# A change to a kernel

A Trainium2 kernel in Tile for eight cores. Each change is traced through the code before it is run; then its result is given, and at the end why.

## The inputs

From the reference program:

~~~python
kernel_name = 'mk_xattn_seq_d1_seqx_r4_30b351'
~~~

The reference program's inputs, by name, type and shape, before any split over the cores:

~~~text
x: bfloat16 [128, 128, 320]
ctx_2048: bfloat16 [128, 128, 512]
L0_xattn_to_q_w: bfloat16 [320, 320]
L0_xattn_to_k_w: bfloat16 [512, 320]
L0_xattn_to_v_w: bfloat16 [512, 320]
L0_xattn_to_k_object_w: bfloat16 [512, 320]
L0_xattn_to_v_object_w: bfloat16 [512, 320]
L0_xattn_to_k_others_w: bfloat16 [512, 320]
L0_xattn_to_v_others_w: bfloat16 [512, 320]
L0_xattn_to_k_ip_w: bfloat16 [512, 320]
L0_xattn_to_v_ip_w: bfloat16 [512, 320]
L0_xattn_to_out_w: bfloat16 [320, 320]
L0_xattn_to_out_b: bfloat16 [320]
~~~

## The kernel

This version passes the check below.

~~~python
import itertools
from concourse import mybir, bass
from concourse.libnrt import get_dma_mask_from_physical, logical_to_physical_core_id, PhysicalAddress
from concourse.masks import make_identity
P = 128
BF = mybir.dt.bfloat16
F32 = mybir.dt.float32
AF = mybir.ActivationFunctionType
ALU = mybir.AluOpType
AX = mybir.AxisListType
NB, S, C, CA, H, D = 16, 128, 320, 512, 20, 16
SEGS = [(0, 77), (77, 81), (81, 85), (85, 128)]
PFX = "L0_xattn_to_"
WK = ["k_w", "k_object_w", "k_others_w", "k_ip_w"]
WV = ["v_w", "v_object_w", "v_others_w", "v_ip_w"]
NCHUNK = 8
PER = NB // NCHUNK
NLAND = 4
SEND, STORE = 17, 21
PE_SUM = 6
TR, OP, LATE = 13, 15, 8
PTB = (3, 3, 3)
MANUAL = {mybir.EngineType.SP, mybir.EngineType.Pool}
def input_shard_spec():
    return {}
def kernel(tc, ins, outs):
    nc = tc.nc
    x, ctx = ins["x"], ins["ctx_2048"]
    out = outs[0]
    ov = out.rearrange("b q c -> q b c")
    w = {k[len(PFX):]: v for k, v in ins.items() if k.startswith(PFX)}
    NG = NB // 4
    with (
        tc.sbuf_pool(name="const", bufs=1) as const,
        tc.sbuf_pool(name="big", bufs=1) as big,
        tc.sbuf_pool(name="work", bufs=2) as work,
        tc.psum_pool(name="ps", bufs=2) as ps,
    ):
        wq = const.tile([P, 6, C], BF, name="wq")
        wkv = [const.tile([P, 4, 2 * C], BF, name=f"wkv{s}") for s in range(4)]
        wo = const.tile([P, 3, C], BF, name="wo")
        bias = const.tile([P, C], BF, name="bias")
        xTs = [big.tile([P, 5, 256], BF, name=f"xT{g}") for g in range(NG)]
        cTs = [big.tile([P, 4, 512], BF, name=f"cT{g}") for g in range(NG)]
        vaug = [big.tile([P, 4, 4, H, D + 1], BF, name=f"vaug{i}") for i in range(2)]
        st = [big.tile([P, 4, H, D + 1], BF, name=f"st{i}") for i in range(2)]
        mine = [big.tile([P, PER, C], BF, name=f"mine{j}") for j in range(NCHUNK)]
        land = [big.tile([P, 7, PER, C], BF, name=f"land{j}") for j in range(NLAND)]
        ident = const.tile([P, P], BF, name="ident")
        mk = const.tile([P, 4], F32, name="mk")
        me = const.tile([P, 1], F32, name="me")
        mo = const.tile([P, 1], F32, name="mo")
        spsum = ps.tile([P, 2, 512], F32, name="s", tag="s")
        pid = nc.sync.partition_id()
        def load_xT(g):
            src = x[bass.ds(pid * NB + 4 * g, 4)].rearrange("b (i t) c -> (b i) (t c)", t=2)
            nc.sync.dma_start_transpose(out=xTs[g][:], in_=src)
        def load_cT(g):
            nc.sync.dma_start_transpose(out=cTs[g][:], in_=ctx[bass.ds(pid * NB + 4 * g, 4)].rearrange("b s c -> (b s) c"))
        def load_xn(g):
            xn = work.tile([P, 4, C], BF, name="xn")
            nc.sync.dma_start(out=xn[:], in_=x[bass.ds(pid * NB + 4 * g, 4)].rearrange("b q c -> q b c"))
            return xn
        def load_k(eng, s):
            eng.dma_start(out=wkv[s][:, :, 0:C], in_=w[WK[s]].rearrange("(k p) c -> p k c", p=P))
        def load_v(eng, s):
            eng.dma_start(out=wkv[s][:, :, C:2 * C], in_=w[WV[s]].rearrange("(k p) c -> p k c", p=P))
        qw, ow = w["q_w"], w["out_w"]
        nc.scalar.dma_start(out=wq[:, 0:2, :], in_=qw[0:256].rearrange("(k p) c -> p k c", p=P))
        nc.scalar.dma_start(out=wq[0:64, 2, :], in_=qw[256:320])
        nc.scalar.dma_start(out=wq[64:128, 3, :], in_=qw[0:64])
        nc.scalar.dma_start(out=wq[:, 4:6, :], in_=qw[64:320].rearrange("(k p) c -> p k c", p=P))
        load_k(nc.scalar, 0)
        load_xT(0)
        load_cT(0)
        for i in (3, 1, 2):
            load_k(nc.sync, i)
        for i in (0, 3, 1, 2):
            load_v(nc.sync, i)
        load_xT(1)
        load_cT(1)
        nc.sync.dma_start(out=wo[:, 0:2, :], in_=ow[0:256].rearrange("(k p) c -> p k c", p=P))
        nc.sync.dma_start(out=wo[0:64, 2, :], in_=ow[256:320])
        nc.sync.dma_start(out=wo[64:128, 2, :], in_=ow[256:320])
        nc.sync.dma_start(out=bias[:], in_=w["out_b"][:].unsqueeze(0).to_broadcast([P, C]))
        junk = const.tile([P, 512], BF, name="junk")
        nc.gpsimd.memset(junk[:], 0.0)
        nc.vector.memset(wq[64:128, 2, :], 0.0)
        nc.vector.memset(wq[0:64, 3, :], 0.0)
        nc.gpsimd.memset(mk[:], 1.0)
        nc.gpsimd.affine_select(out=mk[:], in_=mk[:], pattern=[[-32, 4]], compare_op=ALU.is_ge, fill=0.0, base=0, channel_multiplier=1)
        nc.gpsimd.affine_select(out=mk[:], in_=mk[:], pattern=[[32, 4]], compare_op=ALU.is_ge, fill=0.0, base=15, channel_multiplier=-1)
        nc.vector.tensor_reduce(out=me[:], in_=mk[:], axis=AX.X, op=ALU.add)
        nc.vector.tensor_scalar(mo[:], me[:], -1.0, 1.0, ALU.mult, ALU.add)
        make_identity(nc, ident[:])
        nc.vector.memset(vaug[0][:], 0.0)
        nc.vector.memset(st[0][:, :, :, D:D + 1], 1.0)
        nc.vector.memset(st[1][:, :, :, D:D + 1], 1.0)
        nc.gpsimd.memset(vaug[1][:], 0.0)
        def misc(shape, dt=F32):
            return ps.tile(shape, dt, name="m", tag="m")
        def proj(g, zs):
            xT, cT = xTs[g], cTs[g]
            if g not in res:
                q = work.tile([P, 5, 256], BF, name="q")
                ke = work.tile([P, 5, 256], BF, name="ke")
                ko = work.tile([P, 5, 256], BF, name="ko")
                kr = work.tile([P, 3, 512], BF, name="kr")
                res[g] = (q, ke, ko, vaug[g % 2], kr)
            q, ke, ko, va, kr = res[g]
            s1 = st[g % 2]
            nz = len(zs)
            nb, z0 = 2 * nz, zs[0]
            bsl = slice(z0, 4, 3 - nz)
            csl = slice(128 * z0, 128 * (z0 + nz))
            ks = {0: [(0, 0), (1, 1), (2, 2)], 1: [(3, 2), (4, 3), (5, 4)]}
            cv = cT[:].rearrange("p k (b s) -> p k b s", b=4)
            xv = xT[:].rearrange("p k (b i) -> p k b i", b=4)
            def kvproj(col):
                pk = misc([P, nb, 128])
                for s, (a, b) in enumerate(SEGS):
                    for k in range(4):
                        nc.tensor.matmul(pk[:, :, a:b], lhsT=wkv[s][:, k, col:col + 128], rhs=cv[:, k, bsl, a:b],
                                         start=k == 0, stop=k == 3)
                return pk
            def kvhalf(pk, i, col):
                for s, (a, b) in enumerate(SEGS):
                    for k in range(4):
                        for n in range(2):
                            nc.tensor.matmul(pk[64 * n:64 * n + 64, i, :, a:b], lhsT=wkv[s][:, k, col:col + 64],
                                             rhs=cv[:, k, 2 * n + z0:2 * n + z0 + nz, a:b], start=k == 0, stop=k == 3)
            for m in range(2):
                pq = misc([P, 2, nb, 64])
                for par in range(2):
                    for n, (kw, kx) in enumerate(ks[par]):
                        nc.tensor.matmul(pq[:, par], lhsT=wq[:, kw, m * 128:m * 128 + 128], rhs=xv[:, kx, bsl, :], start=n == 0, stop=n == 2)
                qv = q[:, 2 * m:2 * m + 2, csl].rearrange("p n (b i t) -> p t (n b) i", b=nz, t=2) if nz == 2 else \
                    q[:, 2 * m:2 * m + 2, csl].rearrange("p n (i t) -> p t n i", t=2)
                nc.scalar.copy(qv, pq[:])
                yield
            pq = misc([P, 2, nz, 64])
            for par in range(2):
                for n, (kw, kx) in enumerate(ks[par]):
                    for h in range(2):
                        nc.tensor.matmul(pq[64 * h:64 * h + 64, par], lhsT=wq[:, kw, 256:320],
                                         rhs=xv[:, kx, 2 * h + z0:2 * h + z0 + nz, :], start=n == 0, stop=n == 2)
            nc.scalar.copy(q[:, 4, csl].rearrange("p (b i t) -> p t b i", b=nz, t=2), pq[:])
            yield
            for m in range(2):
                pk = kvproj(128 * m)
                pv_ = pk[:].rearrange("p (n b) s -> p n (b s)", n=2)
                nc.scalar.activation(ke[:, 2 * m:2 * m + 2, csl], pv_, AF.Copy, scale=me[:])
                nc.vector.tensor_scalar(ko[:, 2 * m:2 * m + 2, csl], pv_, mo[:], None, ALU.mult)
                yield
            pk = misc([P, 2, nz, 128])
            kvhalf(pk, 0, 256)
            kvhalf(pk, 1, C)
            pf = pk[:].rearrange("p i b s -> p i (b s)")
            nc.scalar.activation(ke[:, 4, csl], pf[:, 0], AF.Copy, scale=me[:])
            nc.vector.tensor_scalar(ko[:, 4, csl], pf[:, 0], mo[:], None, ALU.mult)
            nc.scalar.copy(kr[:, 0, csl], pf[:, 1])
            yield
            for m in range(2):
                pk = kvproj(384 + 128 * m)
                nc.scalar.copy(kr[:, 1 + m, :].rearrange("p (n c) -> p n c", n=2)[:, :, csl], pk[:].rearrange("p (n b) s -> p n (b s)", n=2))
                yield
            for z in zs:
                tv = misc([P, 5, 128], BF)
                nc.tensor.transpose(tv[:, 0], kr[:, 0, z * 128:z * 128 + 128], ident[:])
                for n in range(2):
                    c0 = (2 * n + z) * 128
                    for m in range(2):
                        nc.tensor.transpose(tv[:, 1 + 2 * n + m], kr[:, 1 + m, c0:c0 + 128], ident[:])
                nc.vector.tensor_copy(s1[:, z:4:2, 0:4, 0:D], tv[:, 0].rearrange("p (b h d) -> p b h d", b=2, d=D))
                nc.vector.tensor_copy(s1[:, z:4:2, 4:H, 0:D], tv[:, 1:5].rearrange("p (b m) (h d) -> p b (m h) d", b=2, d=D))
                if z == zs[-1]:
                    for s, (lo, hi) in enumerate(SEGS):
                        nc.sync.dma_start(out=va[lo:hi, bsl, s], in_=s1[lo:hi, bsl])
                yield
        res, pts, xbs, ots, ons, tps = {}, {}, {}, {}, {}, {}
        def s_unit(t, u):
            g, p, n = t // 4, t // 2, t % 2
            z = p % 2
            b = z + 2 * n
            q, ke, ko, va, _ = res[g]
            if u == 1:
                return
            us = (2,) if u == 2 else (0, 1)
            w_ = 256 if u == 2 else 512
            sps = {v: ps.tile([P, 2, 512], F32, name="s", tag="s") for v in us}
            c0 = z * 128
            for m in ((2,) if u == 2 else (0, 1)):
                for e, kk in enumerate((ke, ko)):
                    for v in us:
                        for i in range(2):
                            r = 2 * (n if u == 2 else v) + i
                            rr = slice(32 * r, 32 * r + 32)
                            row = 4 if u == 2 else 2 * m + n
                            cc0 = (2 * (m % 2) + e) * 128
                            nc.tensor.matmul(sps[v][:, i, cc0:cc0 + 128], lhsT=kk[rr, row, c0:c0 + 128],
                                             rhs=q[rr, row, c0:c0 + 128], start=True, stop=True, tile_position=(32 * r, 0))
            for v in us:
                pt = work.tile([P, 2, w_], BF, name=f"pt{v}", bufs=PTB[v])
                nc.scalar.activation(pt[:], sps[v][:, :, 0:w_], AF.Exp, scale=0.25)
                pts[t, v] = pt
        def pv(t, gi):
            g, p, n = t // 4, t // 2, t % 2
            b = p % 2 + 2 * n
            va = res[g][3]
            if gi == 0:
                ons[p, n] = (work.tile([P, 4, C], BF, name="on", bufs=4), work.tile([P, 4 * H], F32, name="rl"))
            on, rl = ons[p, n]
            h0, nh = ((0, 7), (7, 7), (14, 6))[gi]
            o = ps.tile([P, 7, 4, D + 1], F32, name="o", tag="o")
            for j in range(nh):
                h = h0 + j
                m, r, e = h // 8, (h % 8) // 2, h % 2
                pt = pts[t, 2 if m == 2 else r // 2]
                cc0 = (2 * (m % 2) + e) * 128
                nc.tensor.matmul(o[:, j], lhsT=pt[:, r % 2, cc0:cc0 + 128], rhs=va[:, b, :, h, :], start=True, stop=True)
            rv = rl[:, 4 * h0:4 * (h0 + nh)].rearrange("p (h s) -> p h s", s=4)
            nc.vector.reciprocal(rv, o[:, 0:nh, :, D])
            nc.vector.tensor_tensor(on[:].rearrange("p s (h d) -> p h s d", d=D)[:, h0:h0 + nh],
                                    o[:, 0:nh, :, 0:D], rv.unsqueeze(3).to_broadcast([P, nh, 4, D]), ALU.mult)
            if gi == 2 and p < PE_SUM:
                t2 = work.tile([P, 2, C], BF, name="t2")
                nc.gpsimd.tensor_tensor(t2[:], on[:, 0:2], on[:, 2:4], ALU.add)
                os_ = work.tile([P, 1, C], BF, name="os", bufs=4)
                nc.gpsimd.tensor_tensor(os_[:, 0], t2[:, 0], t2[:, 1], ALU.add)
                ons[p, n] = (os_, rl)
        def trans(p):
            ot = work.tile([P, 5, 128], BF, name="ot")
            tp = ps.tile([P, 5, 128], BF, name="s", tag="s")
            for n in range(2):
                src = ons[p, n][0]
                for m in range(2):
                    nc.tensor.transpose(tp[:, 2 * n + m], src[:, 0, m * 128:m * 128 + 128], ident[:])
                nc.tensor.transpose(tp[64 * n:64 * n + 64, 4], src[:, 0, 256:320], ident[:])
            nc.vector.tensor_copy(ot[:], tp[:])
            ots[p] = ot
        def trans_sum(p, n):
            if n == 0:
                ots[p] = work.tile([P, 5, 128], BF, name="ot")
            ot, src = ots[p], ons[p, n][0]
            tp = ps.tile([P, 4, 128], F32, name="s", tag="s")
            for m in range(3):
                w_ = 128 if m < 2 else 64
                dst = tp[:, m] if m < 2 else tp[64 * n:64 * n + 64, 2]
                for k in range(4):
                    nc.tensor.matmul(dst, lhsT=src[:, k, m * 128:m * 128 + w_], rhs=ident[:], start=k == 0, stop=k == 3)
            nc.scalar.copy(ot[:, 2 * n:2 * n + 2], tp[:, 0:2])
            nc.scalar.copy(ot[64 * n:64 * n + 64, 4], tp[64 * n:64 * n + 64, 2])
        def oproj(p, ns=(0, 1)):
            g, z = divmod(p, 2)
            ot = ots[p]
            for n in ns:
                po = misc([P, C])
                rr = slice(64 * n, 64 * n + 64)
                nc.tensor.matmul(po[:], lhsT=ot[:, 2 * n], rhs=wo[:, 0], start=True, stop=False)
                nc.tensor.matmul(po[:], lhsT=ot[:, 2 * n + 1], rhs=wo[:, 1], start=False, stop=False)
                nc.tensor.matmul(po[:], lhsT=ot[rr, 4], rhs=wo[rr, 2], start=False, stop=True)
                nc.vector.tensor_tensor(mine[p][:, n], po[:], xbs[g][1][:, z + 2 * n], ALU.add)
        def residual_load(g):
            xbs[g] = (load_xn(g), work.tile([P, 4, C], F32, name="xb"))
        def residual(g, z):
            xn, xb = xbs[g]
            nc.gpsimd.tensor_tensor(xb[:, z:z + 3:2], xn[:, z:z + 3:2], bias[:].unsqueeze(1).to_broadcast([P, 2, C]), ALU.add)
        def obatches(r, j):
            b0 = r * NB + 4 * (j // 2) + j % 2
            return ov[:, b0:b0 + 3:2, :]
        def oothers(j, n):
            return out.rearrange("(r b) q c -> q r b c", r=8)[:, 1:8, 4 * (j // 2) + j % 2 + 2 * n, :]
        ENG = [mybir.EngineType.Pool, mybir.EngineType.SP]
        def send(cc, j, first):
            for arm in tc.SwitchCoreId(ENG, n=256):
                r = arm.logical % 8
                if r == 0:
                    if first:
                        cc.wait_entry_barrier(synchronizes=[])
                    nc.sync.dma_start(out=obatches(0, j), in_=mine[j][:])
                else:
                    ph = logical_to_physical_core_id(arm.logical - r, arm.pa.node_id, trn_type="TRN2")
                    pa = PhysicalAddress.from_phys(ph)
                    mask = get_dma_mask_from_physical(arm.pa.phys, ph)
                    cc.remote_dma(land[j % NLAND][:, r - 1], mine[j][:], remote_sem=cc.sems[j % NLAND],
                                  pid=pa.pnc, routing_id=pa.rid, dma_engine_mask=mask)
        def store(cc, j):
            l = land[j % NLAND]
            for arm in tc.SwitchCoreId(ENG, n=256):
                if arm.logical % 8 == 0:
                    cc.wait_inc(cc.sems[j % NLAND], 80, acquire=[l[:]])
                    for n in range(2):
                        nc.sync.dma_start(out=oothers(j, n), in_=l[:, :, n])
        NP = 2 * NG
        todo = {}
        def at(i, f, *a):
            todo.setdefault(i, []).append((f, a))
        for t in range(NB):
            b = 3 * t
            for u in range(3):
                at(b + u, s_unit, t, u)
                at(b + 3 + u, pv, t, u)
        for p in range(NP):
            b = 6 * p
            at(b + 4, residual, p // 2, p % 2)
            if p < PE_SUM:
                at(b + TR, trans, p)
                at(b + OP, oproj, p)
            else:
                for n in range(2):
                    at(b + 3 * n + LATE, trans_sum, p, n)
                    at(b + 3 * n + LATE + 1, oproj, p, (n,))
        last = max(todo)
        sched = tc.manual_schedule(engines=MANUAL)
        sched.__enter__()
        def warm(n):
            for _ in range(n):
                nc.tensor.matmul(spsum[:, 0, :], lhsT=junk[:, 0:128], rhs=junk[:], start=True, stop=True)
        warm(14)
        for n, _ in enumerate(proj(0, (0,))):
            if n < 3:
                warm(4)
        def gather(cc, j, first):
            late = j >= PE_SUM
            at(6 * j + (LATE + 4 if late else SEND), send, cc, j, first)
            at(6 * j + (LATE + 4 + 2 * (j < NCHUNK - 1) if late else STORE), store, cc, j)
        feed = iter(())
        def run(lo, hi):
            nonlocal feed
            for i in range(lo, hi):
                if i == 0:
                    feed = itertools.chain(proj(0, (1,)), proj(1, (0, 1)))
                if i == 12:
                    feed = proj(2, (0, 1))
                if i in (2, 6):
                    g = 2 + i // 6
                    load_xT(g)
                    load_cT(g)
                    residual_load(g - 2)
                if i == 24:
                    feed = itertools.chain(proj(3, (0,)), proj(3, (1,)))
                if i % 12 == 6 and 12 < i < 12 * NG - 12:
                    residual_load(i // 12 + 1)
                n = {0: 4, 1: 3, 2: 3}.get(i, 1) if i < 12 else 1
                for f, a in todo.get(i, ()):
                    f(*a)
                for _ in range(n):
                    next(feed, None)
        cut = 6 * (NLAND - 1) + STORE + 1
        assert cut <= 6 * NLAND + SEND
        run(0, 12)
        for g in range(NG):
            nc.gpsimd.tensor_copy(land[0][0:1, 0, 0, g:g + 1], xTs[g][0:1, 4, 0:1])
            nc.gpsimd.tensor_copy(land[0][0:1, 0, 1, g:g + 1], cTs[g][0:1, 3, 0:1])
        with tc.collective(replica_groups=[list(range(8))], shared_outs=[l[:] for l in land], sems=NLAND, alternate_barrier_sems=True) as cc:
            for j in range(NLAND):
                gather(cc, j, j == 0)
            run(12, cut)
        with tc.collective(replica_groups=[list(range(8))], shared_outs=[l[:] for l in land], sems=NLAND, alternate_barrier_sems=True) as cc:
            for j in range(NLAND, NCHUNK):
                gather(cc, j, j == NLAND)
            run(cut, last + 1)
        sched.__exit__(None, None, None)
~~~

## The check

Each version is built for the chip and then run in the instruction-level simulator with its race detector on. The run must end, and the outputs must be finite and agree with the reference within bounds. A version can fail by a data race, a semaphore race, a deadlock, NaN or inf, wrong values, a read of memory that it has not written, or a refusal by the build. The simulator fills memory that was never written with NaN and refuses most reads of bytes that still belong to an earlier tile. Tile gives a tile its slot at its first write; tiles of one tag take their slots in the order in which the code first writes them, while other ready work may be reordered; a deadlock over slots is found when the kernel is built.

## Change 1, to the kernel above

~~~diff
--- before.py
+++ after.py
@@ -9,7 +9,8 @@
 ALU = mybir.AluOpType
 AX = mybir.AxisListType
 NB, S, C, CA, H, D = 16, 128, 320, 512, 20, 16
-SEGS = [(0, 77), (77, 81), (81, 85), (85, 128)]
+SEGS = [(0, 0, 77, 0), (3, 85, 128, 77)]
+NK = 120
 PFX = "L0_xattn_to_"
 WK = ["k_w", "k_object_w", "k_others_w", "k_ip_w"]
 WV = ["v_w", "v_object_w", "v_others_w", "v_ip_w"]
@@ -72,6 +73,8 @@
         nc.scalar.dma_start(out=wq[:, 4:6, :], in_=qw[64:320].rearrange("(k p) c -> p k c", p=P))
         load_k(nc.scalar, 0)
         load_xT(0)
+        cs = const.tile([NB, 8, CA], BF, name="cs")
+        nc.sync.dma_start(out=cs[:], in_=ctx[bass.ds(pid * NB, NB), 77:85, :])
         load_cT(0)
         for i in (3, 1, 2):
             load_k(nc.sync, i)
@@ -112,22 +115,27 @@
             nz = len(zs)
             nb, z0 = 2 * nz, zs[0]
             bsl = slice(z0, 4, 3 - nz)
+            zsl = slice(z0, z0 + nz)
             csl = slice(128 * z0, 128 * (z0 + nz))
+            def keys(t, row, a=0, b=NK):
+                if isinstance(row, int):
+                    return t[:, row, 0:256].rearrange("p (z s) -> p z s", z=2)[:, zsl, a:b]
+                return t[:, row, 0:256].rearrange("p n (z s) -> p n z s", z=2)[:, :, zsl, a:b]
             ks = {0: [(0, 0), (1, 1), (2, 2)], 1: [(3, 2), (4, 3), (5, 4)]}
             cv = cT[:].rearrange("p k (b s) -> p k b s", b=4)
             xv = xT[:].rearrange("p k (b i) -> p k b i", b=4)
             def kvproj(col):
                 pk = misc([P, nb, 128])
-                for s, (a, b) in enumerate(SEGS):
+                for s, a, b, o in SEGS:
                     for k in range(4):
-                        nc.tensor.matmul(pk[:, :, a:b], lhsT=wkv[s][:, k, col:col + 128], rhs=cv[:, k, bsl, a:b],
+                        nc.tensor.matmul(pk[:, :, o:o + b - a], lhsT=wkv[s][:, k, col:col + 128], rhs=cv[:, k, bsl, a:b],
                                          start=k == 0, stop=k == 3)
                 return pk
             def kvhalf(pk, i, col):
-                for s, (a, b) in enumerate(SEGS):
+                for s, a, b, o in SEGS:
                     for k in range(4):
                         for n in range(2):
-                            nc.tensor.matmul(pk[64 * n:64 * n + 64, i, :, a:b], lhsT=wkv[s][:, k, col:col + 64],
+                            nc.tensor.matmul(pk[64 * n:64 * n + 64, i, :, o:o + b - a], lhsT=wkv[s][:, k, col:col + 64],
                                              rhs=cv[:, k, 2 * n + z0:2 * n + z0 + nz, a:b], start=k == 0, stop=k == 3)
             for m in range(2):
                 pq = misc([P, 2, nb, 64])
@@ -148,35 +156,77 @@
             yield
             for m in range(2):
                 pk = kvproj(128 * m)
-                pv_ = pk[:].rearrange("p (n b) s -> p n (b s)", n=2)
-                nc.scalar.activation(ke[:, 2 * m:2 * m + 2, csl], pv_, AF.Copy, scale=me[:])
-                nc.vector.tensor_scalar(ko[:, 2 * m:2 * m + 2, csl], pv_, mo[:], None, ALU.mult)
+                pv_ = pk[:, :, 0:NK].rearrange("p (n b) s -> p n b s", n=2)
+                nc.scalar.activation(keys(ke, slice(2 * m, 2 * m + 2)), pv_, AF.Copy, scale=me[:])
+                nc.vector.tensor_scalar(keys(ko, slice(2 * m, 2 * m + 2)), pv_, mo[:], None, ALU.mult)
+                for dst, src in ((ke, kes), (ko, kos)):
+                    nc.gpsimd.tensor_copy(keys(dst, slice(2 * m, 2 * m + 2), NK, P), src[:, m, g, :, zsl, :])
                 yield
             pk = misc([P, 2, nz, 128])
             kvhalf(pk, 0, 256)
             kvhalf(pk, 1, C)
-            pf = pk[:].rearrange("p i b s -> p i (b s)")
-            nc.scalar.activation(ke[:, 4, csl], pf[:, 0], AF.Copy, scale=me[:])
-            nc.vector.tensor_scalar(ko[:, 4, csl], pf[:, 0], mo[:], None, ALU.mult)
-            nc.scalar.copy(kr[:, 0, csl], pf[:, 1])
+            nc.scalar.activation(keys(ke, 4), pk[:, 0, :, 0:NK], AF.Copy, scale=me[:])
+            nc.vector.tensor_scalar(keys(ko, 4), pk[:, 0, :, 0:NK], mo[:], None, ALU.mult)
+            for dst, src in ((ke, kes), (ko, kos)):
+                for n in range(2):
+                    rr = slice(64 * n, 64 * n + 64)
+                    nc.gpsimd.tensor_copy(keys(dst, 4, NK, P)[rr], src[rr, 2, g, n, zsl, :])
+            nc.scalar.copy(keys(kr, 0), pk[:, 1, :, 0:NK])
             yield
             for m in range(2):
                 pk = kvproj(384 + 128 * m)
-                nc.scalar.copy(kr[:, 1 + m, :].rearrange("p (n c) -> p n c", n=2)[:, :, csl], pk[:].rearrange("p (n b) s -> p n (b s)", n=2))
+                nc.scalar.copy(kr[:, 1 + m, :].rearrange("p (n z s) -> p n z s", n=2, z=2)[:, :, zsl, 0:NK],
+                               pk[:, :, 0:NK].rearrange("p (n b) s -> p n b s", n=2))
                 yield
             for z in zs:
                 tv = misc([P, 5, 128], BF)
-                nc.tensor.transpose(tv[:, 0], kr[:, 0, z * 128:z * 128 + 128], ident[:])
+                nc.tensor.transpose(tv[0:NK, 0], kr[:, 0, z * 128:z * 128 + NK], ident[:])
                 for n in range(2):
                     c0 = (2 * n + z) * 128
                     for m in range(2):
-                        nc.tensor.transpose(tv[:, 1 + 2 * n + m], kr[:, 1 + m, c0:c0 + 128], ident[:])
-                nc.vector.tensor_copy(s1[:, z:4:2, 0:4, 0:D], tv[:, 0].rearrange("p (b h d) -> p b h d", b=2, d=D))
-                nc.vector.tensor_copy(s1[:, z:4:2, 4:H, 0:D], tv[:, 1:5].rearrange("p (b m) (h d) -> p b (m h) d", b=2, d=D))
+                        nc.tensor.transpose(tv[0:NK, 1 + 2 * n + m], kr[:, 1 + m, c0:c0 + NK], ident[:])
+                nc.vector.tensor_copy(s1[0:NK, z:4:2, 0:4, 0:D], tv[0:NK, 0].rearrange("p (b h d) -> p b h d", b=2, d=D))
+                nc.vector.tensor_copy(s1[0:NK, z:4:2, 4:H, 0:D], tv[0:NK, 1:5].rearrange("p (b m) (h d) -> p b (m h) d", b=2, d=D))
                 if z == zs[-1]:
-                    for s, (lo, hi) in enumerate(SEGS):
-                        nc.sync.dma_start(out=va[lo:hi, bsl, s], in_=s1[lo:hi, bsl])
+                    if zs[0] == 0:
+                        for s in (1, 2):
+                            nc.sync.dma_start(out=vaug[g % 2][NK + 4 * (s - 1):NK + 4 * s, :, s],
+                                              in_=vdram[:, :, :].rearrange("(s t b) h d -> s t b h d", s=2, t=4)[s - 1, :, 4 * g:4 * g + 4])
+                    for s, a, b, o in SEGS:
+                        nc.sync.dma_start(out=va[o:o + b - a, bsl, s], in_=s1[o:o + b - a, bsl])
                 yield
+        kes = const.tile([P, 3, NG, 2, 2, 8], BF, name="kes")
+        kos = const.tile([P, 3, NG, 2, 2, 8], BF, name="kos")
+        vsp = const.tile([P, H, D + 1], BF, name="vsp")
+        vdram = nc.dram_tensor("vdram", [P, H, D + 1], BF)
+        def specials():
+            csT = const.tile([P, 4, P], BF, name="csT")
+            tc_ = misc([P, 4, 8, NB], BF)
+            for k in range(4):
+                for t in range(8):
+                    nc.tensor.transpose(tc_[:, k, t], cs[:, t, 128 * k:128 * k + 128], ident[0:NB, 0:NB])
+            nc.vector.tensor_copy(csT[:], tc_[:].rearrange("p k t b -> p k (t b)"))
+            yield
+            pk = misc([P, 3, 8, NB])
+            for m in range(3):
+                for i in range(2):
+                    for k in range(4):
+                        for n in ((0,) if m < 2 else (0, 1)):
+                            rr = slice(0, 128) if m < 2 else slice(64 * n, 64 * n + 64)
+                            nc.tensor.matmul(pk[rr, m, 4 * i:4 * i + 4], lhsT=wkv[1 + i][:, k, 128 * m:min(128 * m + 128, C)],
+                                             rhs=csT[:, k, 64 * i:64 * i + 64], start=k == 0, stop=k == 3)
+            for dst, msk in ((kes, me), (kos, mo)):
+                nc.vector.tensor_scalar(dst[:].rearrange("p m g n z s -> p m (g n z) s"), pk[:].rearrange("p m s b -> p m b s"), msk[:], None, ALU.mult)
+            yield
+            pw = misc([P, C])
+            for k in range(4):
+                for i in range(2):
+                    nc.tensor.matmul(pw[64 * i:64 * i + 64], lhsT=csT[:, k, 64 * i:64 * i + 64], rhs=wkv[1 + i][:, k, C:2 * C],
+                                     start=k == 0, stop=k == 3)
+            nc.vector.memset(vsp[:, :, D:D + 1], 1.0)
+            nc.vector.tensor_copy(vsp[:, :, 0:D], pw[:].rearrange("p (h d) -> p h d", d=D))
+            nc.sync.dma_start(out=vdram[:, :, :], in_=vsp[:])
+            yield
         res, pts, xbs, ots, ons, tps = {}, {}, {}, {}, {}, {}
         def s_unit(t, u):
             g, p, n = t // 4, t // 2, t % 2
@@ -317,9 +367,12 @@
             for _ in range(n):
                 nc.tensor.matmul(spsum[:, 0, :], lhsT=junk[:, 0:128], rhs=junk[:], start=True, stop=True)
         warm(14)
+        spec = specials()
         for n, _ in enumerate(proj(0, (0,))):
             if n < 3:
                 warm(4)
+            if n in (1, 2, 6):
+                next(spec)
         def gather(cc, j, first):
             late = j >= PE_SUM
             at(6 * j + (LATE + 4 if late else SEND), send, cc, j, first)
~~~

### Trace

1. The hunks, in order.
 - `SEGS` becomes `(s, a, b, o)` for segments 0 and 3 only, and `NK = 120`.
 - `cs` [16, 8, 512] is loaded on SP.
 - `keys()` slices ke/ko/kr. `kvproj` and `kvhalf` write at offset `o`.
 - The ke/ko evacuations cover 120 columns, and Pool fills columns 120:128 from `kes`/`kos`.
 - Value transposes use 120 rows. vaug rows 120:128 come from DRAM tensor `vdram`.
 - `specials()` uses PSUM tag `m` three times and writes csT, kes, kos, vsp and vdram.
 - `next(spec)` runs at n = 1, 2, 6.

2. Key order. Segment 0 keeps rows 0:77. Segment 3 (85:128, 43 keys) goes to 77:120. Segments 1 and 2 take 120:124 and 124:128. Is V in the same order? `s1[o:o+b-a]` gives 0:77 and 77:120, and the special DMA targets `NK+4*(s-1)`, which is 120 for s=1 and 124 for s=2. All other vaug rows stay zero from the memsets. Scores and values share the permutation, so each softmax sum is unchanged.

3. Are kes/kos written before their first read? `proj(0,(0,))` yields 0, 1, 2 for q, 3 and 4 for k, 5 for the half, 6 and 7 for v, 8 for the transposes. csT is made after yield 1 and kes/kos after yield 2. Their first reader is the body leading to yield 3. vdram is written after yield 6 and first read before yield 8. Program order is right, and the names are bound before `proj` is first called.

4. Contents of kes. csT column is 16t+b. For i=0, columns 0:64 are tokens 77..80 with `wkv[1]`; for i=1, 64:128 are 81..84 with `wkv[2]`. pk [P,3,8,16] is 1536 bytes, one bank. It is read as `p m b s`, [P,3,16,8], into (g n z)=16, so batch 4g+2n+z, which agrees with `b = z + 2*n`. For m=2, both 64-partition halves are produced, and Pool takes half n for batch n. The product's output is [.,4,16] against a flat 64-column rhs: 64 elements on each side, in the same order. The printed lines show no rule that demands equal rank.

5. PSUM bits. In pk, group (m,i) finishes all k before the next for m<2. For m=2, n alternates inside k, but the n halves are quadrants 0-1 and 2-3. The Trainium skill's PSUM page says `first_mm` clears bits over bank × written quadrants and leaves data, so both halves and earlier columns survive. In pw, i alternates inside k with partitions 0:64 and 64:128, again separate quadrants. tc_ is 1024 bytes of bf16, each transpose writing 16 aligned even elements and accumulating nothing.

6. Coverage of ke, ko, kr. At nz=1, z0=0, rows 2m:2m+2 get columns 0:120 from PSUM and 120:128 from Pool. At nz=2 both z are filled. Row 4 likewise, in two partition halves. kr columns 120:128 are never written; do the transposes read them? `z*128:z*128+NK` and `c0:c0+NK` stop short, output is `tv[0:NK]`, and the copies read `0:NK`. No unwritten byte is reached. Pool reads and writes only SBUF here, with at most three free dimensions.

7. vdram shape. Rows are 64i+16t+b. The view [s-1, :, 4g:4g+4] is [4,4,20,17]; destination `vaug[g%2][120:124, :, 1]` is also [4,4,20,17]. vsp column D is 1.0, so the denominator includes these keys. A DMA may start at partition 120.

8. Reuse of vaug. The special DMA writes all four batches when `zs[0] == 0`. For g=2 it is traced at i=20 or 21, after pv of t=3 ended at i=14. For g=3 it comes at i=32, while vaug[1]'s last reader, t=7, ended at i=26. Nothing earlier is overwritten, and vaug is tile memory whose accesses Tile orders.

9. Is the vdram readback ordered? The write is `nc.sync.dma_start(out=vdram[:, :, :], in_=vsp[:])`, and the read is another SP DMA. The Trainium skill's DMA page says one queue does not order a later read after an earlier write; a completion wait is needed. No wait is printed, so it must come from Tile's dependency tracking. That tracking records RAW edges at every instruction, and all semaphores are its task. vdram is a kernel-level DRAM tensor rather than a pool tile, and the printed lines do not show whether it has history. If tracked, the read waits; if not, this is a race at g=0. It stays the main residual risk.

10. Space. Before the change, const and big: 3840+20480+1920+640+10240+16384+21760+5440+10240+35840+256+1024+96 = 128160. Work: 5120·4+6144+12288+3072+10240+640+2560·3+10240 = 70784. The addition is 8192+1024+768+768+704 = 11456. The total is 210400 against about 212,800, so about 2,400 bytes remain. PSUM stays at m 2, s 4, o 2 banks.

11. Slots and queues. The tag `m` tiles of `specials` are consumed by Vector within their own step, before the next proj tile needs the slot. SP waits on vsp, whose producers need only cs, weights and ident, all issued earlier on SP or before the loop. Pool's copies wait on ke slots: g=2's ke reuses g=0's, last read by s_unit at i=11. g=3's reuses g=1's, last read by i=23, and proj(3) starts at 24. No cycle forms.

12. Layout, coverage, accumulation, slots and space all close. The riskiest new access is the read of `vdram`, closed only if Tile orders the DRAM write before it, as its tracking of every instruction's accesses suggests. The forecast is a pass, with a data race as the main alternative.

Verdict before the run: it passes the check (chance of passing: 68 in 100).

### Result

The version passed the check.

## Why change 1 passed

A near version read memory that it had not written, or went out of bounds:

~~~text
concourse.bass_interp.WorkerFailure: Worker process crashed during simulation: 1 (exit code 1), 2 (exit code 1), 3 (exit code 1), 4 (exit code 1), 5 (exit code 1), 6 (exit code 1), 7 (exit code 1), 8 (exit code 1)
Worker 1 raised ValueError: cs_150: access pattern [[4096, 16], [1, 4096]] at element offset 0, with 2-byte elements, spans bytes [0, 8192) of each partition, counted from the tensor's first byte there, but the tensor's bytes there are [0, 1024). On trn2 a run past the end does not wrap into the next partition: it lands on whatever is allocated after the tensor in the same one. Keep the access inside the tensor, or allocate one tensor that covers the whole range
[cut]
~~~

From that version to this one (the hunks that bear on the fault; 2 others are left out):

~~~diff
--- before.py
+++ after.py
@@ -74,6 +74,6 @@
         load_k(nc.scalar, 0)
         load_xT(0)
-        cs = const.tile([P, CA], BF, name="cs")
-        nc.sync.dma_start(out=cs[:].rearrange("(b s) c -> b s c", s=8), in_=ctx[bass.ds(pid * NB, NB), 77:85, :])
+        cs = const.tile([NB, 8, CA], BF, name="cs")
+        nc.sync.dma_start(out=cs[:], in_=ctx[bass.ds(pid * NB, NB), 77:85, :])
         load_cT(0)
         for i in (3, 1, 2):
@@ -193,4 +189,8 @@
                 nc.vector.tensor_copy(s1[0:NK, z:4:2, 4:H, 0:D], tv[0:NK, 1:5].rearrange("p (b m) (h d) -> p b (m h) d", b=2, d=D))
                 if z == zs[-1]:
+                    if zs[0] == 0:
+                        for s in (1, 2):
+                            nc.sync.dma_start(out=vaug[g % 2][NK + 4 * (s - 1):NK + 4 * s, :, s],
+                                              in_=vdram[:, :, :].rearrange("(s t b) h d -> s t b h d", s=2, t=4)[s - 1, :, 4 * g:4 * g + 4])
                     for s, a, b, o in SEGS:
                         nc.sync.dma_start(out=va[o:o + b - a, bsl, s], in_=s1[o:o + b - a, bsl])
@@ -199,37 +199,32 @@
         kos = const.tile([P, 3, NG, 2, 2, 8], BF, name="kos")
         vsp = const.tile([P, H, D + 1], BF, name="vsp")
+        vdram = nc.dram_tensor("vdram", [P, H, D + 1], BF)
         def specials():
             csT = const.tile([P, 4, P], BF, name="csT")
-            csC = const.tile([P, 4, 2, 64], BF, name="csC")
-            tc_ = misc([P, 4, P], BF)
+            tc_ = misc([P, 4, 8, NB], BF)
             for k in range(4):
-                nc.tensor.transpose(tc_[:, k], cs[:, 128 * k:128 * k + 128], ident[:])
-            nc.vector.tensor_copy(csT[:], tc_[:])
-            for i in range(2):
-                nc.vector.tensor_copy(csC[:, :, i].rearrange("p k (b t) -> p k b t", t=4),
-                                      tc_[:].rearrange("p k (b t) -> p k b t", t=8)[:, :, :, 4 * i:4 * i + 4])
+                for t in range(8):
+                    nc.tensor.transpose(tc_[:, k, t], cs[:, t, 128 * k:128 * k + 128], ident[0:NB, 0:NB])
+            nc.vector.tensor_copy(csT[:], tc_[:].rearrange("p k t b -> p k (t b)"))
             yield
-            pk = misc([P, 3, NB, 8])
-            cT8 = csT[:].rearrange("p k (b t) -> p k b t", t=8)
+            pk = misc([P, 3, 8, NB])
             for m in range(3):
                 for i in range(2):
                     for k in range(4):
-                        if m < 2:
-                            nc.tensor.matmul(pk[:, m, :, 4 * i:4 * i + 4], lhsT=wkv[1 + i][:, k, 128 * m:128 * m + 128],
-                                             rhs=cT8[:, k, :, 4 * i:4 * i + 4], start=k == 0, stop=k == 3)
-                        else:
-                            for n in range(2):
-                                nc.tensor.matmul(pk[64 * n:64 * n + 64, m, :, 4 * i:4 * i + 4], lhsT=wkv[1 + i][:, k, 256:320],
-                                                 rhs=cT8[:, k, :, 4 * i:4 * i + 4], start=k == 0, stop=k == 3)
+                        for n in ((0,) if m < 2 else (0, 1)):
+                            rr = slice(0, 128) if m < 2 else slice(64 * n, 64 * n + 64)
+                            nc.tensor.matmul(pk[rr, m, 4 * i:4 * i + 4], lhsT=wkv[1 + i][:, k, 128 * m:min(128 * m + 128, C)],
+                                             rhs=csT[:, k, 64 * i:64 * i + 64], start=k == 0, stop=k == 3)
             for dst, msk in ((kes, me), (kos, mo)):
-                nc.vector.tensor_scalar(dst[:].rearrange("p m g n z s -> p (m g n z s)"), pk[:].rearrange("p m b s -> p (m b s)"), msk[:], None, ALU.mult)
+                nc.vector.tensor_scalar(dst[:].rearrange("p m g n z s -> p m (g n z) s"), pk[:].rearrange("p m s b -> p m b s"), msk[:], None, ALU.mult)
             yield
             pw = misc([P, C])
             for k in range(4):
                 for i in range(2):
-                    nc.tensor.matmul(pw[64 * i:64 * i + 64], lhsT=csC[:, k, i], rhs=wkv[1 + i][:, k, C:2 * C],
+                    nc.tensor.matmul(pw[64 * i:64 * i + 64], lhsT=csT[:, k, 64 * i:64 * i + 64], rhs=wkv[1 + i][:, k, C:2 * C],
                                      start=k == 0, stop=k == 3)
             nc.vector.memset(vsp[:, :, D:D + 1], 1.0)
             nc.vector.tensor_copy(vsp[:, :, 0:D], pw[:].rearrange("p (h d) -> p h d", d=D))
+            nc.sync.dma_start(out=vdram[:, :, :], in_=vsp[:])
             yield
         res, pts, xbs, ots, ons, tps = {}, {}, {}, {}, {}, {}
~~~

The place where it could most easily break is getting the eight special tokens of 16 batches into SBUF. The near version kept them on 128 partitions and wrote through `cs[:].rearrange("(b s) c -> b s c", s=8)`. Its message gives that pattern as `[[4096, 16], [1, 4096]]`: the first partition of each batch (a step of 4096 elements is eight rows of 512), then one 8192-byte run, where `cs` has 1024 bytes. The deciding rule is in the message and the Trainium skill's DMA and SBUF pages: only dim 0 selects partitions, and later steps stay in that partition, running on past the end of the tensor's row if they are too long.

Here `cs = const.tile([NB, 8, CA], BF, name="cs")` puts batch on dim 0 and token in the free dimension, so each partition owns 8·512·2 = 8192 bytes and `out=cs[:]` fills exactly those. `cs[:, t, 128 * k:128 * k + 128]` with `ident[0:NB, 0:NB]` then transposes one token at a time into column 16t+b.

The values later need another change of partitions, token×batch into key rows. That goes through `vdram`, where the rearrange is on the DRAM side and `vaug[g % 2][NK + 4 * (s - 1):NK + 4 * s, :, s]` is a plain partition slice. The passing run, with the race detector on, shows no unordered pair on the `vdram` write and readback; a chip run is not run.

The trace in hindsight. Steps 2, 4, 6 and 7 (key order, layout, coverage, `vdram` view) carried the forecast. Step 1 only names `cs` as [16, 8, 512]; no step tests its load against the dim-0 rule, which is what broke the near version. Step 8's "i=20 or 21" is 21: ten yields, the first at 12. The sum of 210400 bytes, with about 2,400 left, recounts correctly. Step 9 rested on a guess that Tile tracks a DRAM tensor made by `nc.dram_tensor`; the printed lines do not show it. The pass settles that doubt for the simulator, and the doubt in step 4 about the matmul's differing ranks.

To carry over. When a change regroups an SBUF tile for a DMA, check that only dim 0 of the SBUF side steps partitions and that the remaining run fits the bytes each partition owns; a regrouping across partitions belongs on the DRAM side or in separate DMAs.
